# A change to a kernel

A Trainium2 kernel in Tile. Each change is traced through the code before it is run; then its result is given, and at the end why.

## The inputs

The reference program's inputs, by name, type and shape:

~~~text
x: float32 [4, 512, 512]
ctx_1024: float32 [4, 512, 256]
L0_attn_Wqkv_w: float32 [4096, 512]
L0_attn_Wqkv_b: float32 [4096]
L0_attn_lambda_q1: float32 [128]
L0_attn_lambda_k1: float32 [128]
L0_attn_lambda_q2: float32 [128]
L0_attn_lambda_k2: float32 [128]
L0_attn_subln_w: float32 [256]
L0_attn_out_w: float32 [512, 2048]
L0_attn_out_b: float32 [512]
L0_xattn_in_proj_w: float32 [512, 256]
L0_xattn_conv_w: float32 [512, 1, 4]
L0_xattn_conv_b: float32 [512]
L0_xattn_x_proj_w: float32 [48, 512]
L0_xattn_dt_proj_w: float32 [512, 16]
L0_xattn_dt_proj_b: float32 [512]
L0_xattn_A_log: float32 [512, 16]
L0_xattn_D: float32 [512]
L0_ffn_sw1: float32 [256, 512]
L0_ffn_swg: float32 [256, 512]
L0_ffn_sw2: float32 [512, 256]
L0_ffn_rw1: float32 [16, 256, 128]
L0_ffn_rwg: float32 [16, 256, 128]
L0_ffn_rw2: float32 [16, 128, 256]
L0_ffn_Wg: float32 [16, 512]
L0_ffn_Wdown: float32 [128, 512]
L0_ffn_Wup: float32 [512, 128]
L0_ffn_biases: float32 [16]
~~~

## The kernel

This version passes the check below.

~~~python
import math
from contextlib import ExitStack
import concourse.bass as bass
import concourse.tile as tile
from concourse import mybir
from concourse.masks import make_causal_mask, make_identity
from concourse._compat import with_exitstack
F32 = mybir.dt.float32
AF = mybir.ActivationFunctionType
ALU = mybir.AluOpType
AX = mybir.AxisListType
PSUM = bass.MemoryType.PSUM
DRAM = bass.MemoryType.DRAM
P = 128
B, S, HID = 4, 512, 512
NT = S // P
NH, NG, HD = 8, 4, 128
LAMBDA_INIT = 0.8 - 0.6 * math.exp(-0.3 * 1)
EPS = 1e-5
CTX, DI, NST, DTR, KC = 256, 512, 16, 16, 4
ND = DI // P
LAT, FH, NE, SCALE = 128, 256, 16, 2.5
NEG = -1e30
AHEAD = 1200
PER_UNIT, PER_EXPERT = 54 / 160, 19 / 37
def hurried(tc, steps, ahead):
    while True:
        with tc.high_priority(offset=ahead):
            try:
                next(steps)
            except StopIteration:
                return
        yield
def beside(main, side, per_main):
    owed = 0.0
    for _ in main:
        owed += per_main
        while owed >= 1:
            next(side, None)
            owed -= 1
@with_exitstack
def decoder_kernel(
    ctx: ExitStack,
    tc: tile.TileContext,
    x, xT, ctxT,
    wqkvT, bqkv, bv, lam4, subln, owT, ob,
    inT, convw, convb, xpT, dtT, dtb, alog, dskip,
    sw1T, swgT, sw2T, rw1T, rwgT, rw2T, wgT, wdT, wuT, gbias,
    out,
):
    nc = tc.nc
    const = ctx.enter_context(tc.tile_pool(name="const", bufs=1))
    small = ctx.enter_context(tc.tile_pool(name="small", bufs=4))
    dram = ctx.enter_context(tc.tile_pool(name="scratch", bufs=1, space=DRAM))
    sp = ctx.enter_context(tc.tile_pool(name="scan", bufs=1))
    wk_ = ctx.enter_context(tc.tile_pool(name="work", bufs=2))
    wp = ctx.enter_context(tc.tile_pool(name="weights", bufs=1))
    ps_s = ctx.enter_context(tc.tile_pool(name="ps_s", bufs=3, space=PSUM))
    ps_t = ctx.enter_context(tc.tile_pool(name="ps_t", bufs=1, space=PSUM))
    ps_o = ctx.enter_context(tc.tile_pool(name="ps_o", bufs=1, space=PSUM))
    ps_m = ctx.enter_context(tc.tile_pool(name="ps_m", bufs=2, space=PSUM))
    ps_x = ctx.enter_context(tc.tile_pool(name="ps_x", bufs=1, space=PSUM))
    def load(pool, shape, src, tag, name=None, bufs=None):
        t = pool.tile(shape, F32, tag=tag, name=name or tag, bufs=bufs)
        nc.sync.dma_start(out=t, in_=src)
        return t
    ident = const.tile([P, P], F32, tag="ident", name="ident")
    make_identity(nc, ident)
    mhalf = const.tile([P, NT], F32, tag="mhalf", name="mhalf")
    nc.gpsimd.memset(mhalf, -0.5)
    one = const.tile([P, 1], F32, tag="one", name="one")
    nc.gpsimd.memset(one, 1.0)
    res = [const.tile([P, NT, HID], F32, tag=f"res{b}", name=f"res{b}") for b in range(B)]
    bc_d = [dram.tile([2, NST, S], F32, tag=f"bc{b}", name=f"bc_d{b}") for b in range(B)]
    y_d = [dram.tile([P, ND, S], F32, tag=f"y{b}", name=f"y_d{b}") for b in range(B)]
    w_dr = [dram.tile([NE, S], F32, tag=f"w{b}", name=f"w_dr{b}") for b in range(B)]
    das = [const.tile([P, 2, S], F32, tag=f"da{k}", name=f"da{k}") for k in range(3)]
    for t in das:
        nc.gpsimd.memset(t[:, 1, 0:1], 0.0)
    def layernorm(src, dst):
        st = small.tile([P, NT, 6], F32, tag="ln_st", name="ln_st")
        mv = small.tile([P, NT, 2], F32, tag="ln_mv", name="ln_mv")
        ve = small.tile([P, NT], F32, tag="ln_ve", name="ln_ve")
        rs = small.tile([P, NT], F32, tag="ln_rs", name="ln_rs")
        nb = small.tile([P, NT], F32, tag="ln_nb", name="ln_nb")
        for i in range(NT):
            nc.vector.bn_stats(out=st[:, i, :], in_=src[:, i, :])
            nc.vector.bn_aggr(out=mv[:, i, :], in_=st[:, i, :])
        nc.vector.tensor_scalar(ve, mv[:, :, 1], EPS, None, ALU.add)
        nc.gpsimd.tensor_tensor(rs, ve, mhalf, ALU.pow)
        nc.vector.scalar_tensor_tensor(nb, mv[:, :, 0], -1.0, rs, ALU.mult, ALU.mult)
        for i in range(NT):
            nc.scalar.activation(
                dst[:, i, :], src[:, i, :], AF.Identity, bias=nb[:, i : i + 1], scale=rs[:, i : i + 1]
            )
    def load_qkv(g):
        q = slice(g * 512, (g + 1) * 512)
        k = slice(2048 + g * 256, 2048 + (g + 1) * 256)
        v = slice(3072 + g * 256, 3072 + (g + 1) * 256)
        wk = load(wp, [P, 4, 256], wqkvT[:, k].rearrange("(c p) n -> p c n", p=P), "wk")
        wv = load(wp, [P, 4, 256], wqkvT[:, v].rearrange("(c p) n -> p c n", p=P), "wv")
        wq = load(wp, [P, 4, 512], wqkvT[:, q].rearrange("(c p) n -> p c n", p=P), "wq")
        return wq, wk, wv
    def load_ow(g):
        return load(wp, [P, 4, HID], owT[g * 512 : (g + 1) * 512, :].rearrange("(c p) n -> p c n", p=P), "ow")
    def load_xT(b):
        return load(wk_, [P, 4, S], xT[b].rearrange("(c p) t -> p c t", p=P), "t8", "xT", bufs=1)
    xT0 = load_xT(0)
    w0 = load_qkv(0)
    bq = load(const, [P, 32], bqkv, "bq")
    w_in = load(const, [P, 2, DI], inT.rearrange("(c p) n -> p c n", p=P), "w_in")
    cw = load(const, [P, ND, KC], convw, "cw")
    cb = load(const, [P, ND], convb, "cb")
    cT0 = load(sp, [P, 2, S], ctxT[0].rearrange("(c p) t -> p c t", p=P), "pair", "cT", bufs=2)
    bvb = load(const, [P, NG * 256], bv.partition_broadcast(P), "bvb")
    w_xp = load(const, [P, ND, 48], xpT.rearrange("(c p) n -> p c n", p=P), "w_xp")
    w_dt = load(const, [DTR, DI], dtT, "w_dt")
    db = load(const, [P, ND], dtb, "db")
    dsk = load(const, [P, ND], dskip, "dsk")
    a_neg = load(const, [P, ND, NST], alog, "a_neg")
    nc.scalar.activation(a_neg, a_neg, AF.Exp)
    nc.vector.tensor_scalar(a_neg, a_neg, -1.0, None, ALU.mult)
    sub = load(const, [P, 2], subln, "sub")
    nc.vector.tensor_scalar(sub, sub, 1.0 - LAMBDA_INIT, None, ALU.mult)
    lt = load(sp, [P, 4 * HD], lam4.partition_broadcast(P), "xm", "lt", bufs=2)
    lt = lt.rearrange("p (a c d) -> p a c d", a=2, c=2)
    lp = sp.tile([P, 2, HD], F32, tag="xm", name="lp", bufs=2)
    ls = const.tile([P, 2], F32, tag="ls", name="ls")
    nlam = const.tile([P, 1], F32, tag="nlam", name="nlam")
    nc.vector.tensor_tensor(lp, lt[:, :, 0, :], lt[:, :, 1, :], ALU.mult)
    nc.vector.tensor_reduce(ls, lp, AX.X, ALU.add)
    nc.scalar.activation(ls, ls, AF.Exp)
    nc.vector.tensor_tensor(nlam, ls[:, 1:2], ls[:, 0:1], ALU.subtract)
    nc.vector.tensor_scalar(nlam, nlam, -LAMBDA_INIT, None, ALU.add)
    mask = const.tile([P, S], F32, tag="mask", name="mask")
    nc.gpsimd.memset(mask[:, : S - P], 0.0)
    make_causal_mask(nc, mask[:, S - P :], NEG)
    obb = load(wk_, [P, HID], ob.partition_broadcast(P), "pT", "obb")
    for b in range(B):
        nc.sync.dma_start(out=res[b], in_=x[b].rearrange("(i p) d -> p i d", p=P))
        nc.gpsimd.tensor_tensor(res[b], res[b], obb.unsqueeze(1).to_broadcast([P, NT, HID]), ALU.add)
    qk_scale = HD ** -0.5
    def project_T(dst, w, n, xTb, col):
        ps = ps_m.tile([P, S], F32, tag="mm", name="ps_qk")
        for c in range(4):
            nc.tensor.matmul(
                ps, lhsT=w[:, c, n * P : (n + 1) * P], rhs=xTb[:, c, :], start=(c == 0), stop=(c == 3)
            )
        nc.scalar.activation(dst, ps, AF.Identity, bias=bq[:, col : col + 1])
    def attention():
        for g in range(NG):
            wq, wk, wv = w0 if g == 0 else load_qkv(g)
            ow = load_ow(g)
            for b in range(B):
                xTb = xT0 if g == 0 and b == 0 else load_xT(b)
                kT = wk_.tile([P, 2, S], F32, tag="kT", name="kT")
                for c in range(2):
                    project_T(kT[:, c, :], wk, c, xTb, 16 + g * 2 + c)
                v = wk_.tile([P, NT, 256], F32, tag="v", name="v")
                for i in range(NT):
                    ps = ps_m.tile([P, S], F32, tag="mm", name="ps_v")
                    for c in range(4):
                        nc.tensor.matmul(
                            ps[:, :256], lhsT=xTb[:, c, i * P : (i + 1) * P], rhs=wv[:, c, :],
                            start=(c == 0), stop=(c == 3),
                        )
                    nc.vector.tensor_tensor(
                        v[:, i, :], ps[:, :256], bvb[:, g * 256 : (g + 1) * 256], ALU.add
                    )
                yield
                qTs = []
                for hh in range(2):
                    qT = wk_.tile([P, 2, S], F32, tag="qT", name="qT")
                    for c in range(2):
                        project_T(qT[:, c, :], wq, hh * 2 + c, xTb, (g * 2 + hh) * 2 + c)
                    qTs.append(qT)
                oTs = []
                for hh in range(2):
                    qT = qTs[hh]
                    o = wk_.tile([P, NT, 256], F32, tag="o", name="o")
                    ms = small.tile([P, NT], F32, tag="ms", name="ms")
                    for i in range(NT):
                        w = (i + 1) * P
                        nm = small.tile([P, 2], F32, tag="nm", name="nm")
                        sm = small.tile([P, 2], F32, tag="sm", name="sm")
                        e = wk_.tile([P, 2, S], F32, tag="e", name="e")
                        for c in range(2):
                            s = ps_s.tile([P, S], F32, tag="s", name="s")
                            nc.tensor.matmul(
                                s[:, :w], lhsT=qT[:, c, i * P : w], rhs=kT[:, c, :w], start=True, stop=True
                            )
                            nc.vector.tensor_tensor_reduce(
                                out=e[:, c, :w], in0=s[:, :w], in1=mask[:, S - w :], scale=-qk_scale, scalar=3e38,
                                op0=ALU.add, op1=ALU.min, accum_out=nm[:, c : c + 1],
                            )
                            nc.scalar.activation(
                                e[:, c, :w], e[:, c, :w], AF.Exp, bias=nm[:, c : c + 1], scale=-1.0,
                                accum_out=sm[:, c : c + 1],
                            )
                        rl = small.tile([P, 2], F32, tag="rl", name="rl")
                        cf = small.tile([P, 1], F32, tag="cf", name="cf")
                        nc.vector.reciprocal(rl, sm)
                        nc.vector.scalar_tensor_tensor(
                            cf, sm[:, 0:1], nlam, rl[:, 1:2], ALU.mult, ALU.mult
                        )
                        nc.vector.scalar_tensor_tensor(
                            e[:, 0, :w], e[:, 1, :w], cf, e[:, 0, :w], ALU.mult, ALU.add
                        )
                        pt = ps_t.tile([P, S], F32, tag="tr", name="pt")
                        for j in range(i + 1):
                            nc.tensor.transpose(
                                pt[:, j * P : (j + 1) * P], e[:, 0, j * P : (j + 1) * P], ident
                            )
                        pT = wk_.tile([P, S], F32, tag="pT", name="pT")
                        nc.scalar.copy(pT[:, :w], pt[:, :w])
                        po = ps_o.tile([P, 256], F32, tag="po", name="po")
                        for j in range(i + 1):
                            nc.tensor.matmul(
                                po, lhsT=pT[:, j * P : (j + 1) * P], rhs=v[:, j, :],
                                start=(j == 0), stop=(j == i),
                            )
                        nc.scalar.activation(o[:, i, :], po, AF.Copy, scale=rl[:, 0:1])
                        sq = wk_.tile([P, 256], F32, tag="sq", name="sq", bufs=1)
                        nc.scalar.activation(sq, o[:, i, :], AF.Square, accum_out=ms[:, i : i + 1])
                        yield
                    rs = small.tile([P, NT], F32, tag="rs", name="rs")
                    nc.vector.tensor_scalar(ms, ms, 1.0 / 256, EPS, ALU.mult, ALU.add)
                    nc.gpsimd.tensor_tensor(rs, ms, mhalf, ALU.pow)
                    for i in range(NT):
                        nc.scalar.activation(o[:, i, :], o[:, i, :], AF.Copy, scale=rs[:, i : i + 1])
                    oT = wk_.tile([P, 2, S], F32, tag="oT", name="oT")
                    for c in range(2):
                        pt = ps_t.tile([P, S], F32, tag="tr", name="pt_o")
                        for i in range(NT):
                            nc.tensor.transpose(
                                pt[:, i * P : (i + 1) * P], o[:, i, c * P : (c + 1) * P], ident
                            )
                        nc.scalar.activation(oT[:, c, :], pt, AF.Copy, scale=sub[:, c : c + 1])
                    oTs.append(oT)
                for i in range(NT):
                    ps = ps_m.tile([P, HID], F32, tag="mm", name="ps_out")
                    for c in range(4):
                        nc.tensor.matmul(
                            ps, lhsT=oTs[c // 2][:, c % 2, i * P : (i + 1) * P], rhs=ow[:, c, :],
                            start=(c == 0), stop=(c == 3),
                        )
                    nc.vector.tensor_tensor(res[b][:, i, :], res[b][:, i, :], ps, ALU.add)
                if g == NG - 1:
                    layernorm(res[b], res[b])
                yield
    def scan():
        turn = 0
        for b in range(B):
            cT = cT0 if b == 0 else load(
                sp, [P, 2, S], ctxT[b].rearrange("(c p) t -> p c t", p=P), "pair", "cT", bufs=2
            )
            y = sp.tile([P, ND, S], F32, tag="y", name="y")
            dt = sp.tile([P, ND, S], F32, tag="dt", name="dt")
            du = sp.tile([P, ND, S], F32, tag="du", name="du")
            for d in range(ND):
                ps = ps_x.tile([P, S], F32, tag="x", name="ps_in")
                for c in range(2):
                    nc.tensor.matmul(
                        ps, lhsT=w_in[:, c, d * P : (d + 1) * P], rhs=cT[:, c, :], start=(c == 0), stop=(c == 1)
                    )
                xm = sp.tile([P, S + KC - 1], F32, tag="xm", name="xm", bufs=2)
                nc.gpsimd.memset(xm[:, : KC - 1], 0.0)
                nc.scalar.copy(xm[:, KC - 1 :], ps)
                cv = dt[:, d, :]
                nc.vector.tensor_scalar(
                    cv, xm[:, :S], cw[:, d, 0:1], cb[:, d : d + 1], ALU.mult, ALU.add
                )
                for k in range(1, KC):
                    nc.vector.scalar_tensor_tensor(
                        cv, xm[:, k : k + S], cw[:, d, k : k + 1], cv, ALU.mult, ALU.add
                    )
            yield
            nc.scalar.activation(du, dt, AF.Sigmoid)
            nc.gpsimd.tensor_tensor(y, dt, du, ALU.mult)
            ps = ps_x.tile([P, S], F32, tag="x", name="ps_x")
            for d in range(ND):
                nc.tensor.matmul(
                    ps[:48, :], lhsT=w_xp[:, d, :], rhs=y[:, d, :], start=(d == 0), stop=(d == ND - 1)
                )
            xd = sp.tile([48, S], F32, tag="xd", name="xd")
            nc.scalar.copy(xd, ps[:48, :])
            nc.sync.dma_start(out=bc_d[b].rearrange("t n l -> (t n) l"), in_=xd[DTR:48, :])
            yield
            low = []
            for d in range(ND):
                ps = ps_x.tile([P, S], F32, tag="x", name="ps_dt")
                nc.tensor.matmul(
                    ps, lhsT=w_dt[:, d * P : (d + 1) * P], rhs=xd[:DTR, :], start=True, stop=True
                )
                t = du[:, d, :]
                nc.scalar.activation(t, ps, AF.Abs, bias=db[:, d : d + 1])
                nc.vector.tensor_scalar(dt[:, d, :], ps, db[:, d : d + 1], 0.0, ALU.add, ALU.max)
                nc.scalar.activation(t, t, AF.Exp, scale=-1.0)
                if d % 2 == 0:
                    low.append(sp.tile([P, 2, S], F32, tag="h", name="lo", bufs=3))
                lo = low[-1][:, d % 2, :]
                nc.vector.tensor_scalar(lo, t, 1.0, -1.0, ALU.add, ALU.add)
                nc.vector.tensor_tensor(lo, t, lo, ALU.subtract)
            nc.scalar.activation(du, du, AF.Ln, bias=one)
            for d in range(ND):
                nc.gpsimd.tensor_tensor(du[:, d, :], du[:, d, :], low[d // 2][:, d % 2, :], ALU.add)
                nc.gpsimd.tensor_tensor(dt[:, d, :], dt[:, d, :], du[:, d, :], ALU.add)
                nc.gpsimd.tensor_tensor(du[:, d, :], dt[:, d, :], y[:, d, :], ALU.mult)
                nc.vector.tensor_scalar(y[:, d, :], y[:, d, :], dsk[:, d : d + 1], None, ALU.mult)
            for n in range(NST):
                bc = sp.tile([P, 2, S], F32, tag="pair", name="bc", bufs=2)
                nc.sync.dma_start(out=bc, in_=bc_d[b][:, n, :].partition_broadcast(P))
                for d in range(0, ND, 2):
                    h = sp.tile([P, 2, S], F32, tag="h", name="h", bufs=3)
                    nc.vector.tensor_tensor(
                        h, du[:, d : d + 2, :], bc[:, 0:1, :].to_broadcast([P, 2, S]), ALU.mult
                    )
                    da = das[turn % 3]
                    turn += 1
                    nc.scalar.activation(da[:, 0, :], dt[:, d, :], AF.Exp, scale=a_neg[:, d, n : n + 1])
                    nc.scalar.activation(
                        da[:, 1, 1:], dt[:, d + 1, 1:], AF.Exp, scale=a_neg[:, d + 1, n : n + 1]
                    )
                    hf = h.rearrange("p a t -> p (a t)")
                    nc.vector.tensor_tensor_scan(
                        hf, da.rearrange("p a t -> p (a t)"), hf, 0.0, ALU.mult, ALU.add
                    )
                    nc.vector.tensor_tensor(h, h, bc[:, 1:2, :].to_broadcast([P, 2, S]), ALU.mult)
                    nc.vector.tensor_tensor(y[:, d : d + 2, :], y[:, d : d + 2, :], h, ALU.add)
                yield
            nc.sync.dma_start(out=y_d[b], in_=y)
    def glu(pg, ph, dst):
        r = wk_.tile([P, S], F32, tag="e", name="relu")
        nc.scalar.activation(r, pg, AF.Relu)
        nc.scalar.activation(r, r, AF.Square)
        nc.vector.tensor_tensor(dst, r, ph, ALU.mult)
    def prologue(b):
        yb = load(wk_, [P, ND, S], y_d[b], "t8", "yb", bufs=1)
        for i in range(NT):
            sg = wk_.tile([P, HID], F32, tag="pT", name="sg")
            nc.scalar.activation(sg, res[b][:, i, :], AF.Sigmoid)
            nc.gpsimd.tensor_tensor(sg, sg, res[b][:, i, :], ALU.mult)
            nc.vector.tensor_tensor(yb[:, i, :], yb[:, i, :], sg, ALU.mult)
        for i in range(NT):
            pt = ps_t.tile([P, HID], F32, tag="tr", name="pt_y")
            for d in range(ND):
                nc.tensor.transpose(pt[:, d * P : (d + 1) * P], yb[:, d, i * P : (i + 1) * P], ident)
            nc.vector.tensor_tensor(res[b][:, i, :], res[b][:, i, :], pt, ALU.add)
        layernorm(res[b], res[b])
        x2T = wk_.tile([P, 4, S], F32, tag="t8", name="x2T", bufs=1)
        for c in range(4):
            pt = ps_t.tile([P, S], F32, tag="tr", name="pt_x")
            for i in range(NT):
                nc.tensor.transpose(pt[:, i * P : (i + 1) * P], res[b][:, i, c * P : (c + 1) * P], ident)
            nc.scalar.copy(x2T[:, c, :], pt)
        pl = ps_m.tile([P, S], F32, tag="mm", name="ps_gate")
        for i in range(NT):
            for c in range(4):
                nc.tensor.matmul(
                    pl[:, i * NE : (i + 1) * NE], lhsT=x2T[:, c, i * P : (i + 1) * P], rhs=w_g[:, c, :],
                    start=(c == 0), stop=(c == 3),
                )
        pr = small.tile([P, NT, NE], F32, tag="pr", name="pr")
        nc.scalar.activation(pr.rearrange("p i e -> p (i e)"), pl[:, : NT * NE], AF.Sigmoid)
        sc = small.tile([P, NT, NE], F32, tag="sc", name="sc")
        nc.vector.tensor_tensor(sc, pr, gb.unsqueeze(1).to_broadcast([P, NT, NE]), ALU.add)
        m8 = small.tile([P, NT, 8], F32, tag="m8", name="m8")
        rp = small.tile([P, NT, NE], F32, tag="rp", name="rp")
        for i in range(NT):
            nc.vector.max(out=m8[:, i, :], in_=sc[:, i, :])
            nc.vector.match_replace(
                out=rp[:, i, :], in_to_replace=m8[:, i, :], in_values=sc[:, i, :], imm_value=-3e38
            )
        nc.vector.tensor_tensor(rp, rp, sc, ALU.not_equal)
        nc.vector.tensor_tensor(pr, pr, rp, ALU.mult)
        sp_ = small.tile([P, NT], F32, tag="sp", name="sp")
        nc.vector.tensor_reduce(sp_, pr, AX.X, ALU.add)
        nc.vector.reciprocal(sp_, sp_)
        nc.vector.scalar_tensor_tensor(
            pr, pr, SCALE, sp_.unsqueeze(2).to_broadcast([P, NT, NE]), ALU.mult, ALU.mult
        )
        pt = ps_t.tile([P, S], F32, tag="tr", name="pt_w")
        for i in range(NT):
            nc.tensor.transpose(pt[:NE, i * P : (i + 1) * P], pr[:, i, :], ident)
        wT = wk_.tile([NE, S], F32, tag="sq", name="wT", bufs=1)
        nc.scalar.copy(wT, pt[:NE, :])
        nc.sync.dma_start(out=w_dr[b], in_=wT)
        ps = ps_m.tile([P, S], F32, tag="mm", name="ps_lat")
        for c in range(4):
            nc.tensor.matmul(ps, lhsT=w_d[:, c, :], rhs=x2T[:, c, :], start=(c == 0), stop=(c == 3))
        xl = wk_.tile([P, S], F32, tag="kT", name="xl")
        nc.scalar.copy(xl, ps)
        sh = wk_.tile([P, 2, S], F32, tag="v", name="sh")
        for k in range(2):
            pg = ps_s.tile([P, S], F32, tag="s", name="pg_s")
            for c in range(4):
                nc.tensor.matmul(
                    pg, lhsT=w_sg[:, c, k * P : (k + 1) * P], rhs=x2T[:, c, :], start=(c == 0), stop=(c == 3)
                )
            ph = ps_s.tile([P, S], F32, tag="s", name="ph_s")
            for c in range(4):
                nc.tensor.matmul(
                    ph, lhsT=w_s1[:, c, k * P : (k + 1) * P], rhs=x2T[:, c, :], start=(c == 0), stop=(c == 3)
                )
            glu(pg, ph, sh[:, k, :])
        return xl, sh
    sc_steps = scan()
    beside(hurried(tc, attention(), AHEAD), sc_steps, PER_UNIT)
    w_g = load(wp, [P, 4, NE], wgT.rearrange("(c p) n -> p c n", p=P), "w_g")
    gb = load(wp, [P, NE], gbias.partition_broadcast(P), "gb")
    w_d = load(wp, [P, 4, LAT], wdT.rearrange("(c p) n -> p c n", p=P), "w_d")
    w_sg = load(wp, [P, 4, FH], swgT.rearrange("(c p) n -> p c n", p=P), "wk", "w_sg")
    w_s1 = load(wp, [P, 4, FH], sw1T.rearrange("(c p) n -> p c n", p=P), "wv", "w_s1")
    w_s2 = load(wp, [P, 2, HID], sw2T.rearrange("(c p) n -> p c n", p=P), "wq", "w_s2")
    w_u = load(wp, [P, HID], wuT, "ow", "w_u")
    def feed():
        ahead = prologue(0)
        yield
        for b in range(B):
            xl, sh = ahead
            pa = ps_o.tile([P, S], F32, tag="po", name="pa")
            for e in range(NE):
                if e == NE // 4 and b + 1 < B:
                    ahead = prologue(b + 1)
                w_e = wp.tile([P, 3, FH], F32, tag="w_e", name="w_e", bufs=2)
                nc.sync.dma_start(out=w_e[:, 0, :], in_=rwgT[:, e, :])
                nc.sync.dma_start(out=w_e[:, 1, :], in_=rw1T[:, e, :])
                nc.sync.dma_start(out=w_e[:, 2, :].rearrange("p (k n) -> p k n", k=2), in_=rw2T[:, e, :, :])
                wb = wk_.tile([P, S], F32, tag="qT", name="wb")
                nc.sync.dma_start(out=wb, in_=w_dr[b][e, :].partition_broadcast(P))
                xw = wk_.tile([P, S], F32, tag="oT", name="xw")
                nc.gpsimd.tensor_tensor(xw, xl, wb, ALU.mult)
                for k in range(2):
                    pg = ps_s.tile([P, S], F32, tag="s", name="pg")
                    nc.tensor.matmul(pg, lhsT=w_e[:, 0, k * P : (k + 1) * P], rhs=xl, start=True, stop=True)
                    ph = ps_s.tile([P, S], F32, tag="s", name="ph")
                    nc.tensor.matmul(ph, lhsT=w_e[:, 1, k * P : (k + 1) * P], rhs=xw, start=True, stop=True)
                    ht = wk_.tile([P, S], F32, tag="o", name="ht")
                    glu(pg, ph, ht)
                    nc.tensor.matmul(
                        pa, lhsT=w_e[:, 2, k * LAT : (k + 1) * LAT], rhs=ht,
                        start=(e == 0 and k == 0), stop=(e == NE - 1 and k == 1),
                    )
                yield
            aT = wk_.tile([P, S], F32, tag="pT", name="aT")
            nc.scalar.copy(aT, pa)
            for i in range(NT):
                po = ps_m.tile([P, HID], F32, tag="mm", name="ps_y")
                for k in range(2):
                    nc.tensor.matmul(
                        po, lhsT=sh[:, k, i * P : (i + 1) * P], rhs=w_s2[:, k, :], start=(k == 0), stop=False
                    )
                nc.tensor.matmul(po, lhsT=aT[:, i * P : (i + 1) * P], rhs=w_u, start=False, stop=True)
                nc.vector.tensor_tensor(res[b][:, i, :], res[b][:, i, :], po, ALU.add)
            layernorm(res[b], res[b])
            nc.sync.dma_start(out=out[b].rearrange("(i p) d -> p i d", p=P), in_=res[b])
            yield
    beside(hurried(tc, feed(), AHEAD), sc_steps, PER_EXPERT)
def _layout(i):
    import numpy as np
    def cols(a, *shape):
        a = np.asarray(a).reshape(-1, P, *shape)
        return np.swapaxes(a, 0, 1)
    d = {
        "x": i["x"],
        "xT": np.swapaxes(i["x"], 1, 2),
        "ctxT": np.swapaxes(i["ctx_1024"], 1, 2),
        "wqkvT": i["L0_attn_Wqkv_w"].T,
        "bqkv": cols(i["L0_attn_Wqkv_b"]),
        "bv": i["L0_attn_Wqkv_b"][3072:],
        "lam4": np.concatenate([i[f"L0_attn_lambda_{n}"] for n in ("q1", "k1", "q2", "k2")]),
        "subln": cols(i["L0_attn_subln_w"]),
        "owT": i["L0_attn_out_w"].T,
        "ob": i["L0_attn_out_b"],
        "inT": i["L0_xattn_in_proj_w"].T,
        "convw": cols(i["L0_xattn_conv_w"], KC),
        "convb": cols(i["L0_xattn_conv_b"]),
        "xpT": i["L0_xattn_x_proj_w"].T,
        "dtT": i["L0_xattn_dt_proj_w"].T,
        "dtb": cols(i["L0_xattn_dt_proj_b"]),
        "alog": cols(i["L0_xattn_A_log"], NST),
        "dskip": cols(i["L0_xattn_D"]),
        "sw1T": i["L0_ffn_sw1"].T,
        "swgT": i["L0_ffn_swg"].T,
        "sw2T": i["L0_ffn_sw2"].T,
        "rw1T": i["L0_ffn_rw1"].transpose(2, 0, 1),
        "rwgT": i["L0_ffn_rwg"].transpose(2, 0, 1),
        "rw2T": i["L0_ffn_rw2"].reshape(NE, LAT, 2, P).transpose(3, 0, 2, 1),
        "wgT": i["L0_ffn_Wg"].T,
        "wdT": i["L0_ffn_Wdown"].T,
        "wuT": i["L0_ffn_Wup"].T,
        "gbias": i["L0_ffn_biases"],
    }
    return {k: np.ascontiguousarray(v) for k, v in d.items()}
def kernel(**inputs):
    import numpy as _np
    import concourse.bacc as _bacc
    from concourse.bass_utils import run_bass_kernel_spmd as _run
    nc = _bacc.Bacc("TRN2", target_bir_lowering=False, num_devices=1)
    arrays, args = {}, []
    for name, a in _layout({k: _np.asarray(v) for k, v in inputs.items()}).items():
        arrays[f"in_{name}_dram"] = a
        args.append(
            nc.dram_tensor(f"in_{name}_dram", a.shape, mybir.dt.from_np(a.dtype), kind="ExternalInput").ap()
        )
    args.append(nc.dram_tensor("out_0_dram", (B, S, HID), F32, kind="ExternalOutput").ap())
    with tile.TileContext(nc) as tc:
        decoder_kernel(tc, *args)
    r = _run(nc, [arrays], core_ids=[0])
    return r.results[0]["out_0_dram"]
~~~

## The check

Each version is built for the chip and then run in the instruction-level simulator with its race detector on. The run must end, and the outputs must be finite and agree with the reference within bounds. A version can fail by a data race, a semaphore race, a deadlock, NaN or inf, wrong values, a read of memory that it has not written, or a refusal by the build. The simulator fills memory that was never written with NaN and refuses most reads of bytes that still belong to an earlier tile. Tile gives a tile its slot at its first write; tiles of one tag take their slots in the order in which the code first writes them, while other ready work may be reordered; a deadlock over slots is found when the kernel is built.

## Change 1, to the kernel above

~~~diff
--- before.py
+++ after.py
@@ -21,20 +21,21 @@
 ND = DI // P
 LAT, FH, NE, SCALE = 128, 256, 16, 2.5
 NEG = -1e30
-AHEAD = 1200
-PER_UNIT, PER_EXPERT = 54 / 160, 19 / 37
+AHEAD = 600
+STEPS = 1 + 8 * (NG * B - 1) + 2
+SHARE = (54 / STEPS, 19 / 38)
 def hurried(tc, steps, ahead):
     while True:
         with tc.high_priority(offset=ahead):
             try:
-                next(steps)
+                k = next(steps)
             except StopIteration:
                 return
-        yield
-def beside(main, side, per_main):
+        yield k
+def beside(main, side, share):
     owed = 0.0
-    for _ in main:
-        owed += per_main
+    for k in main:
+        owed += share[k]
         while owed >= 1:
             next(side, None)
             owed -= 1
@@ -56,10 +57,9 @@
     wk_ = ctx.enter_context(tc.tile_pool(name="work", bufs=2))
     wp = ctx.enter_context(tc.tile_pool(name="weights", bufs=1))
     ps_s = ctx.enter_context(tc.tile_pool(name="ps_s", bufs=3, space=PSUM))
-    ps_t = ctx.enter_context(tc.tile_pool(name="ps_t", bufs=1, space=PSUM))
+    ps_t = ctx.enter_context(tc.tile_pool(name="ps_t", bufs=2, space=PSUM))
     ps_o = ctx.enter_context(tc.tile_pool(name="ps_o", bufs=1, space=PSUM))
     ps_m = ctx.enter_context(tc.tile_pool(name="ps_m", bufs=2, space=PSUM))
-    ps_x = ctx.enter_context(tc.tile_pool(name="ps_x", bufs=1, space=PSUM))
     def load(pool, shape, src, tag, name=None, bufs=None):
         t = pool.tile(shape, F32, tag=tag, name=name or tag, bufs=bufs)
         nc.sync.dma_start(out=t, in_=src)
@@ -74,7 +74,7 @@
     bc_d = [dram.tile([2, NST, S], F32, tag=f"bc{b}", name=f"bc_d{b}") for b in range(B)]
     y_d = [dram.tile([P, ND, S], F32, tag=f"y{b}", name=f"y_d{b}") for b in range(B)]
     w_dr = [dram.tile([NE, S], F32, tag=f"w{b}", name=f"w_dr{b}") for b in range(B)]
-    das = [const.tile([P, 2, S], F32, tag=f"da{k}", name=f"da{k}") for k in range(3)]
+    das = [const.tile([P, 2, S], F32, tag=f"da{k}", name=f"da{k}") for k in range(2)]
     for t in das:
         nc.gpsimd.memset(t[:, 1, 0:1], 0.0)
     def layernorm(src, dst):
@@ -93,26 +93,28 @@
             nc.scalar.activation(
                 dst[:, i, :], src[:, i, :], AF.Identity, bias=nb[:, i : i + 1], scale=rs[:, i : i + 1]
             )
-    def load_qkv(g):
-        q = slice(g * 512, (g + 1) * 512)
+    def load_kv(g):
         k = slice(2048 + g * 256, 2048 + (g + 1) * 256)
         v = slice(3072 + g * 256, 3072 + (g + 1) * 256)
         wk = load(wp, [P, 4, 256], wqkvT[:, k].rearrange("(c p) n -> p c n", p=P), "wk")
         wv = load(wp, [P, 4, 256], wqkvT[:, v].rearrange("(c p) n -> p c n", p=P), "wv")
-        wq = load(wp, [P, 4, 512], wqkvT[:, q].rearrange("(c p) n -> p c n", p=P), "wq")
-        return wq, wk, wv
+        bvb = load(wp, [P, 256], bv[g * 256 : (g + 1) * 256].partition_broadcast(P), "bvb")
+        return wk, wv, bvb
+    def load_q(g):
+        q = slice(g * 512, (g + 1) * 512)
+        return load(wp, [P, 4, 512], wqkvT[:, q].rearrange("(c p) n -> p c n", p=P), "wq")
     def load_ow(g):
         return load(wp, [P, 4, HID], owT[g * 512 : (g + 1) * 512, :].rearrange("(c p) n -> p c n", p=P), "ow")
     def load_xT(b):
         return load(wk_, [P, 4, S], xT[b].rearrange("(c p) t -> p c t", p=P), "t8", "xT", bufs=1)
     xT0 = load_xT(0)
-    w0 = load_qkv(0)
+    kv0 = load_kv(0)
+    wq0 = load_q(0)
     bq = load(const, [P, 32], bqkv, "bq")
     w_in = load(const, [P, 2, DI], inT.rearrange("(c p) n -> p c n", p=P), "w_in")
     cw = load(const, [P, ND, KC], convw, "cw")
     cb = load(const, [P, ND], convb, "cb")
     cT0 = load(sp, [P, 2, S], ctxT[0].rearrange("(c p) t -> p c t", p=P), "pair", "cT", bufs=2)
-    bvb = load(const, [P, NG * 256], bv.partition_broadcast(P), "bvb")
     w_xp = load(const, [P, ND, 48], xpT.rearrange("(c p) n -> p c n", p=P), "w_xp")
     w_dt = load(const, [DTR, DI], dtT, "w_dt")
     db = load(const, [P, ND], dtb, "db")
@@ -140,6 +142,7 @@
         nc.sync.dma_start(out=res[b], in_=x[b].rearrange("(i p) d -> p i d", p=P))
         nc.gpsimd.tensor_tensor(res[b], res[b], obb.unsqueeze(1).to_broadcast([P, NT, HID]), ALU.add)
     qk_scale = HD ** -0.5
+    po2 = ps_o.tile([P, 2, 256], F32, tag="po", name="po")
     def project_T(dst, w, n, xTb, col):
         ps = ps_m.tile([P, S], F32, tag="mm", name="ps_qk")
         for c in range(4):
@@ -147,106 +150,161 @@
                 ps, lhsT=w[:, c, n * P : (n + 1) * P], rhs=xTb[:, c, :], start=(c == 0), stop=(c == 3)
             )
         nc.scalar.activation(dst, ps, AF.Identity, bias=bq[:, col : col + 1])
+    class Unit:
+        def __init__(self, u):
+            self.g, self.b = u // B, u % B
+    def project_k(u, c):
+        if c == 0:
+            u.kT = wk_.tile([P, 2, S], F32, tag="kT", name="kT")
+        project_T(u.kT[:, c, :], u.wk, c, u.xT, 16 + u.g * 2 + c)
+    def project_v(u, half):
+        if half == 0:
+            u.v = wk_.tile([P, NT, 256], F32, tag="v", name="v")
+        for i in (2 * half, 2 * half + 1):
+            ps = ps_m.tile([P, S], F32, tag="mm", name="ps_v")
+            for c in range(4):
+                nc.tensor.matmul(
+                    ps[:, :256], lhsT=u.xT[:, c, i * P : (i + 1) * P], rhs=u.wv[:, c, :],
+                    start=(c == 0), stop=(c == 3),
+                )
+            nc.vector.tensor_tensor(u.v[:, i, :], ps[:, :256], u.bvb, ALU.add)
+    def project_q(u, hh, c):
+        if c == 0:
+            u.qT[hh] = wk_.tile([P, 2, S], F32, tag="qT", name="qT")
+        project_T(u.qT[hh][:, c, :], u.wq, hh * 2 + c, u.xT, (u.g * 2 + hh) * 2 + c)
+    def softmax(u, hh, i):
+        w = (i + 1) * P
+        if i == 0:
+            u.l1[hh] = small.tile([P, NT], F32, tag="l1", name="l1")
+        nm = small.tile([P, 2], F32, tag="nm", name="nm")
+        l2 = small.tile([P, 1], F32, tag="l2", name="l2")
+        e = wk_.tile([P, 2, S], F32, tag="e", name="e", bufs=3)
+        sums = (u.l1[hh][:, i : i + 1], l2)
+        for c in range(2):
+            s = ps_s.tile([P, S], F32, tag="s", name="s")
+            nc.tensor.matmul(
+                s[:, :w], lhsT=u.qT[hh][:, c, i * P : w], rhs=u.kT[:, c, :w], start=True, stop=True
+            )
+            nc.vector.tensor_tensor_reduce(
+                out=e[:, c, :w], in0=s[:, :w], in1=mask[:, S - w :], scale=-qk_scale, scalar=3e38,
+                op0=ALU.add, op1=ALU.min, accum_out=nm[:, c : c + 1],
+            )
+            nc.scalar.activation(
+                e[:, c, :w], e[:, c, :w], AF.Exp, bias=nm[:, c : c + 1], scale=-1.0, accum_out=sums[c]
+            )
+        cf = small.tile([P, 1], F32, tag="cf", name="cf")
+        nc.vector.reciprocal(l2, l2)
+        nc.vector.scalar_tensor_tensor(cf, sums[0], nlam, l2, ALU.mult, ALU.mult)
+        nc.vector.scalar_tensor_tensor(e[:, 0, :w], e[:, 1, :w], cf, e[:, 0, :w], ALU.mult, ALU.add)
+        return u, hh, i, e
+    def values(u, hh, i, e):
+        w = (i + 1) * P
+        if i == 0:
+            u.o[hh] = wk_.tile([P, NT, 256], F32, tag="o", name="o")
+            u.ms[hh] = small.tile([P, NT], F32, tag="ms", name="ms")
+        pt = ps_t.tile([P, S], F32, tag="tr", name="pt")
+        for j in range(i + 1):
+            nc.tensor.transpose(pt[:, j * P : (j + 1) * P], e[:, 0, j * P : (j + 1) * P], ident)
+        pT = wk_.tile([P, S], F32, tag="pT", name="pT")
+        nc.scalar.copy(pT[:, :w], pt[:, :w])
+        po = po2[:, i % 2, :]
+        for j in range(i + 1):
+            nc.tensor.matmul(
+                po, lhsT=pT[:, j * P : (j + 1) * P], rhs=u.v[:, j, :], start=(j == 0), stop=(j == i)
+            )
+        nc.scalar.copy(u.o[hh][:, i, :], po)
+        sq = wk_.tile([P, 256], F32, tag="sq", name="sq", bufs=1)
+        nc.scalar.activation(sq, po, AF.Square, accum_out=u.ms[hh][:, i : i + 1])
+        if i == NT - 1:
+            l1, ms = u.l1[hh], u.ms[hh]
+            rs = small.tile([P, NT], F32, tag="rs", name="rs")
+            nc.vector.scalar_tensor_tensor(rs, l1, EPS, l1, ALU.mult, ALU.mult)
+            nc.vector.scalar_tensor_tensor(ms, ms, 1.0 / 256, rs, ALU.mult, ALU.add)
+            nc.gpsimd.tensor_tensor(rs, ms, mhalf, ALU.pow)
+            for k in range(NT):
+                nc.scalar.activation(u.o[hh][:, k, :], u.o[hh][:, k, :], AF.Copy, scale=rs[:, k : k + 1])
+    def turn_o(u, hh):
+        oT = wk_.tile([P, 2, S], F32, tag="oT", name="oT")
+        for c in range(2):
+            pt = ps_t.tile([P, S], F32, tag="tr", name="pt_o")
+            for i in range(NT):
+                nc.tensor.transpose(
+                    pt[:, i * P : (i + 1) * P], u.o[hh][:, i, c * P : (c + 1) * P], ident
+                )
+            nc.scalar.activation(oT[:, c, :], pt, AF.Copy, scale=sub[:, c : c + 1])
+        u.oT[hh] = oT
+    def project_out(u, i):
+        ps = ps_m.tile([P, HID], F32, tag="mm", name="ps_out")
+        for c in range(4):
+            nc.tensor.matmul(
+                ps, lhsT=u.oT[c // 2][:, c % 2, i * P : (i + 1) * P], rhs=u.ow[:, c, :],
+                start=(c == 0), stop=(c == 3),
+            )
+        nc.vector.tensor_tensor(res[u.b][:, i, :], res[u.b][:, i, :], ps, ALU.add)
+        if i == NT - 1 and u.g == NG - 1:
+            layernorm(res[u.b], res[u.b])
     def attention():
-        for g in range(NG):
-            wq, wk, wv = w0 if g == 0 else load_qkv(g)
-            ow = load_ow(g)
-            for b in range(B):
-                xTb = xT0 if g == 0 and b == 0 else load_xT(b)
-                kT = wk_.tile([P, 2, S], F32, tag="kT", name="kT")
-                for c in range(2):
-                    project_T(kT[:, c, :], wk, c, xTb, 16 + g * 2 + c)
-                v = wk_.tile([P, NT, 256], F32, tag="v", name="v")
-                for i in range(NT):
-                    ps = ps_m.tile([P, S], F32, tag="mm", name="ps_v")
-                    for c in range(4):
-                        nc.tensor.matmul(
-                            ps[:, :256], lhsT=xTb[:, c, i * P : (i + 1) * P], rhs=wv[:, c, :],
-                            start=(c == 0), stop=(c == 3),
-                        )
-                    nc.vector.tensor_tensor(
-                        v[:, i, :], ps[:, :256], bvb[:, g * 256 : (g + 1) * 256], ALU.add
-                    )
-                yield
-                qTs = []
-                for hh in range(2):
-                    qT = wk_.tile([P, 2, S], F32, tag="qT", name="qT")
-                    for c in range(2):
-                        project_T(qT[:, c, :], wq, hh * 2 + c, xTb, (g * 2 + hh) * 2 + c)
-                    qTs.append(qT)
-                oTs = []
-                for hh in range(2):
-                    qT = qTs[hh]
-                    o = wk_.tile([P, NT, 256], F32, tag="o", name="o")
-                    ms = small.tile([P, NT], F32, tag="ms", name="ms")
-                    for i in range(NT):
-                        w = (i + 1) * P
-                        nm = small.tile([P, 2], F32, tag="nm", name="nm")
-                        sm = small.tile([P, 2], F32, tag="sm", name="sm")
-                        e = wk_.tile([P, 2, S], F32, tag="e", name="e")
-                        for c in range(2):
-                            s = ps_s.tile([P, S], F32, tag="s", name="s")
-                            nc.tensor.matmul(
-                                s[:, :w], lhsT=qT[:, c, i * P : w], rhs=kT[:, c, :w], start=True, stop=True
-                            )
-                            nc.vector.tensor_tensor_reduce(
-                                out=e[:, c, :w], in0=s[:, :w], in1=mask[:, S - w :], scale=-qk_scale, scalar=3e38,
-                                op0=ALU.add, op1=ALU.min, accum_out=nm[:, c : c + 1],
-                            )
-                            nc.scalar.activation(
-                                e[:, c, :w], e[:, c, :w], AF.Exp, bias=nm[:, c : c + 1], scale=-1.0,
-                                accum_out=sm[:, c : c + 1],
-                            )
-                        rl = small.tile([P, 2], F32, tag="rl", name="rl")
-                        cf = small.tile([P, 1], F32, tag="cf", name="cf")
-                        nc.vector.reciprocal(rl, sm)
-                        nc.vector.scalar_tensor_tensor(
-                            cf, sm[:, 0:1], nlam, rl[:, 1:2], ALU.mult, ALU.mult
-                        )
-                        nc.vector.scalar_tensor_tensor(
-                            e[:, 0, :w], e[:, 1, :w], cf, e[:, 0, :w], ALU.mult, ALU.add
-                        )
-                        pt = ps_t.tile([P, S], F32, tag="tr", name="pt")
-                        for j in range(i + 1):
-                            nc.tensor.transpose(
-                                pt[:, j * P : (j + 1) * P], e[:, 0, j * P : (j + 1) * P], ident
-                            )
-                        pT = wk_.tile([P, S], F32, tag="pT", name="pT")
-                        nc.scalar.copy(pT[:, :w], pt[:, :w])
-                        po = ps_o.tile([P, 256], F32, tag="po", name="po")
-                        for j in range(i + 1):
-                            nc.tensor.matmul(
-                                po, lhsT=pT[:, j * P : (j + 1) * P], rhs=v[:, j, :],
-                                start=(j == 0), stop=(j == i),
-                            )
-                        nc.scalar.activation(o[:, i, :], po, AF.Copy, scale=rl[:, 0:1])
-                        sq = wk_.tile([P, 256], F32, tag="sq", name="sq", bufs=1)
-                        nc.scalar.activation(sq, o[:, i, :], AF.Square, accum_out=ms[:, i : i + 1])
-                        yield
-                    rs = small.tile([P, NT], F32, tag="rs", name="rs")
-                    nc.vector.tensor_scalar(ms, ms, 1.0 / 256, EPS, ALU.mult, ALU.add)
-                    nc.gpsimd.tensor_tensor(rs, ms, mhalf, ALU.pow)
-                    for i in range(NT):
-                        nc.scalar.activation(o[:, i, :], o[:, i, :], AF.Copy, scale=rs[:, i : i + 1])
-                    oT = wk_.tile([P, 2, S], F32, tag="oT", name="oT")
-                    for c in range(2):
-                        pt = ps_t.tile([P, S], F32, tag="tr", name="pt_o")
-                        for i in range(NT):
-                            nc.tensor.transpose(
-                                pt[:, i * P : (i + 1) * P], o[:, i, c * P : (c + 1) * P], ident
-                            )
-                        nc.scalar.activation(oT[:, c, :], pt, AF.Copy, scale=sub[:, c : c + 1])
-                    oTs.append(oT)
-                for i in range(NT):
-                    ps = ps_m.tile([P, HID], F32, tag="mm", name="ps_out")
-                    for c in range(4):
-                        nc.tensor.matmul(
-                            ps, lhsT=oTs[c // 2][:, c % 2, i * P : (i + 1) * P], rhs=ow[:, c, :],
-                            start=(c == 0), stop=(c == 3),
-                        )
-                    nc.vector.tensor_tensor(res[b][:, i, :], res[b][:, i, :], ps, ALU.add)
-                if g == NG - 1:
-                    layernorm(res[b], res[b])
+        NU = NG * B
+        def begin(n):
+            u = Unit(n)
+            u.qT, u.o, u.ms, u.l1, u.oT = {}, {}, {}, {}, {}
+            u.xT = xT0 if n == 0 else load_xT(u.b)
+            if u.b == 0:
+                u.wk, u.wv, u.bvb = kv0 if n == 0 else load_kv(u.g)
+            else:
+                p = units[n - 1]
+                u.wk, u.wv, u.bvb = p.wk, p.wv, p.bvb
+            return u
+        def weights_q(n):
+            u = units[n]
+            u.wq = (wq0 if n == 0 else load_q(u.g)) if u.b == 0 else units[n - 1].wq
+        units = {0: begin(0)}
+        u = units[0]
+        project_k(u, 0)
+        project_k(u, 1)
+        weights_q(0)
+        project_q(u, 0, 0)
+        project_q(u, 0, 1)
+        project_v(u, 0)
+        project_v(u, 1)
+        yield
+        waiting = []
+        for n in range(NU + 1):
+            u = units.get(n)
+            p = units.get(n - 1)
+            q = None
+            for t in range(8):
+                hh, i = divmod(t, NT)
+                if u is not None:
+                    waiting.append(softmax(u, hh, i))
+                    if t == 0:
+                        project_q(u, 1, 0)
+                        project_q(u, 1, 1)
+                    if n + 1 < NU:
+                        if t == 1:
+                            q = units[n + 1] = begin(n + 1)
+                        elif t in (2, 3):
+                            project_k(q, t - 2)
+                        elif t in (4, 5):
+                            project_v(q, t - 4)
+                        elif t in (6, 7):
+                            if t == 6:
+                                weights_q(n + 1)
+                            project_q(q, 0, t - 6)
+                while waiting and (len(waiting) > 2 or u is None):
+                    values(*waiting.pop(0))
+                    if u is None:
+                        break
+                if t == 3 and p is not None:
+                    turn_o(p, 1)
+                    p.ow = load_ow(p.g) if p.b == 0 else units[n - 2].ow
+                if t in (4, 5, 6) and p is not None:
+                    for i in {4: (0,), 5: (1,), 6: (2, 3)}[t]:
+                        project_out(p, i)
+                if t == 7 and u is not None:
+                    turn_o(u, 0)
+                if u is None and t > 6:
+                    break
                 yield
     def scan():
         turn = 0
@@ -258,7 +316,7 @@
             dt = sp.tile([P, ND, S], F32, tag="dt", name="dt")
             du = sp.tile([P, ND, S], F32, tag="du", name="du")
             for d in range(ND):
-                ps = ps_x.tile([P, S], F32, tag="x", name="ps_in")
+                ps = ps_m.tile([P, S], F32, tag="mm", name="ps_in")
                 for c in range(2):
                     nc.tensor.matmul(
                         ps, lhsT=w_in[:, c, d * P : (d + 1) * P], rhs=cT[:, c, :], start=(c == 0), stop=(c == 1)
@@ -277,7 +335,7 @@
             yield
             nc.scalar.activation(du, dt, AF.Sigmoid)
             nc.gpsimd.tensor_tensor(y, dt, du, ALU.mult)
-            ps = ps_x.tile([P, S], F32, tag="x", name="ps_x")
+            ps = ps_m.tile([P, S], F32, tag="mm", name="ps_x")
             for d in range(ND):
                 nc.tensor.matmul(
                     ps[:48, :], lhsT=w_xp[:, d, :], rhs=y[:, d, :], start=(d == 0), stop=(d == ND - 1)
@@ -288,7 +346,7 @@
             yield
             low = []
             for d in range(ND):
-                ps = ps_x.tile([P, S], F32, tag="x", name="ps_dt")
+                ps = ps_m.tile([P, S], F32, tag="mm", name="ps_dt")
                 nc.tensor.matmul(
                     ps, lhsT=w_dt[:, d * P : (d + 1) * P], rhs=xd[:DTR, :], start=True, stop=True
                 )
@@ -315,7 +373,7 @@
                     nc.vector.tensor_tensor(
                         h, du[:, d : d + 2, :], bc[:, 0:1, :].to_broadcast([P, 2, S]), ALU.mult
                     )
-                    da = das[turn % 3]
+                    da = das[turn % 2]
                     turn += 1
                     nc.scalar.activation(da[:, 0, :], dt[:, d, :], AF.Exp, scale=a_neg[:, d, n : n + 1])
                     nc.scalar.activation(
@@ -330,11 +388,11 @@
                 yield
             nc.sync.dma_start(out=y_d[b], in_=y)
     def glu(pg, ph, dst):
-        r = wk_.tile([P, S], F32, tag="e", name="relu")
+        r = wk_.tile([P, S], F32, tag="e", name="relu", bufs=3)
         nc.scalar.activation(r, pg, AF.Relu)
         nc.scalar.activation(r, r, AF.Square)
         nc.vector.tensor_tensor(dst, r, ph, ALU.mult)
-    def prologue(b):
+    def prologue(b, w_sg, w_s1):
         yb = load(wk_, [P, ND, S], y_d[b], "t8", "yb", bufs=1)
         for i in range(NT):
             sg = wk_.tile([P, HID], F32, tag="pT", name="sg")
@@ -382,7 +440,7 @@
         pt = ps_t.tile([P, S], F32, tag="tr", name="pt_w")
         for i in range(NT):
             nc.tensor.transpose(pt[:NE, i * P : (i + 1) * P], pr[:, i, :], ident)
-        wT = wk_.tile([NE, S], F32, tag="sq", name="wT", bufs=1)
+        wT = wk_.tile([NE, S], F32, tag="pT", name="wT")
         nc.scalar.copy(wT, pt[:NE, :])
         nc.sync.dma_start(out=w_dr[b], in_=wT)
         ps = ps_m.tile([P, S], F32, tag="mm", name="ps_lat")
@@ -404,25 +462,27 @@
                 )
             glu(pg, ph, sh[:, k, :])
         return xl, sh
-    sc_steps = scan()
-    beside(hurried(tc, attention(), AHEAD), sc_steps, PER_UNIT)
     w_g = load(wp, [P, 4, NE], wgT.rearrange("(c p) n -> p c n", p=P), "w_g")
     gb = load(wp, [P, NE], gbias.partition_broadcast(P), "gb")
     w_d = load(wp, [P, 4, LAT], wdT.rearrange("(c p) n -> p c n", p=P), "w_d")
-    w_sg = load(wp, [P, 4, FH], swgT.rearrange("(c p) n -> p c n", p=P), "wk", "w_sg")
-    w_s1 = load(wp, [P, 4, FH], sw1T.rearrange("(c p) n -> p c n", p=P), "wv", "w_s1")
-    w_s2 = load(wp, [P, 2, HID], sw2T.rearrange("(c p) n -> p c n", p=P), "wq", "w_s2")
-    w_u = load(wp, [P, HID], wuT, "ow", "w_u")
+    def shared_weights():
+        w_sg = load(wp, [P, 4, FH], swgT.rearrange("(c p) n -> p c n", p=P), "wk", "w_sg")
+        w_s1 = load(wp, [P, 4, FH], sw1T.rearrange("(c p) n -> p c n", p=P), "wv", "w_s1")
+        w_s2 = wp.tile([P, 3, HID], F32, tag="wq", name="w_s2")
+        nc.sync.dma_start(out=w_s2[:, :2, :], in_=sw2T.rearrange("(c p) n -> p c n", p=P))
+        nc.sync.dma_start(out=w_s2[:, 2, :], in_=wuT)
+        return w_sg, w_s1, w_s2
     def feed():
-        ahead = prologue(0)
-        yield
+        w_sg, w_s1, w_s2 = shared_weights()
+        ahead = prologue(0, w_sg, w_s1)
+        yield 1
         for b in range(B):
             xl, sh = ahead
-            pa = ps_o.tile([P, S], F32, tag="po", name="pa")
+            pa = ps_t.tile([P, S], F32, tag="tr", name="pa")
             for e in range(NE):
                 if e == NE // 4 and b + 1 < B:
-                    ahead = prologue(b + 1)
-                w_e = wp.tile([P, 3, FH], F32, tag="w_e", name="w_e", bufs=2)
+                    ahead = prologue(b + 1, w_sg, w_s1)
+                w_e = wp.tile([P, 3, FH], F32, tag="w_e", name="w_e", bufs=3)
                 nc.sync.dma_start(out=w_e[:, 0, :], in_=rwgT[:, e, :])
                 nc.sync.dma_start(out=w_e[:, 1, :], in_=rw1T[:, e, :])
                 nc.sync.dma_start(out=w_e[:, 2, :].rearrange("p (k n) -> p k n", k=2), in_=rw2T[:, e, :, :])
@@ -441,7 +501,7 @@
                         pa, lhsT=w_e[:, 2, k * LAT : (k + 1) * LAT], rhs=ht,
                         start=(e == 0 and k == 0), stop=(e == NE - 1 and k == 1),
                     )
-                yield
+                yield 1
             aT = wk_.tile([P, S], F32, tag="pT", name="aT")
             nc.scalar.copy(aT, pa)
             for i in range(NT):
@@ -450,12 +510,20 @@
                     nc.tensor.matmul(
                         po, lhsT=sh[:, k, i * P : (i + 1) * P], rhs=w_s2[:, k, :], start=(k == 0), stop=False
                     )
-                nc.tensor.matmul(po, lhsT=aT[:, i * P : (i + 1) * P], rhs=w_u, start=False, stop=True)
+                nc.tensor.matmul(po, lhsT=aT[:, i * P : (i + 1) * P], rhs=w_s2[:, 2, :], start=False, stop=True)
                 nc.vector.tensor_tensor(res[b][:, i, :], res[b][:, i, :], po, ALU.add)
             layernorm(res[b], res[b])
             nc.sync.dma_start(out=out[b].rearrange("(i p) d -> p i d", p=P), in_=res[b])
-            yield
-    beside(hurried(tc, feed(), AHEAD), sc_steps, PER_EXPERT)
+            yield 1
+    def work():
+        att, ffn = attention(), feed()
+        for _ in range(STEPS):
+            next(att)
+            yield 0
+        for k in ffn:
+            yield k
+            next(att, None)
+    beside(hurried(tc, work(), AHEAD), scan(), SHARE)
 def _layout(i):
     import numpy as np
     def cols(a, *shape):
~~~

### Trace

1. The hunks in order.
 - Pacing: `AHEAD` becomes 600, `STEPS = 1 + 8 * (NG * B - 1) + 2` and `SHARE = (54 / STEPS, 19 / 38)`.
 - PSUM: `ps_t` goes 1→2 and `ps_x` is removed; the scan takes tag "mm" of `ps_m`.
 - SBUF: `das` goes 3→2, `bvb` becomes per group in `wp`, "e" goes 2→3, "w_e" goes 2→3, and `wT` moves from "sq" to "pT".
 - `po2` is one [P,2,256] PSUM tile for all units.
 - Attention is rewritten as `Unit` pieces, a software pipeline with a lag of two softmaxes. The normalisation uses `l1`.
 - `pa` moves from "po" to "tr", and `w_u` becomes the third row of `w_s2`.
 - `work()` interleaves the end of attention with `feed()`.

2. PSUM space. The banks are 3 + 2 + 1 + 2 = 8, and the Trainium skill gives 8 banks of 2 KiB per partition. `po2` is 2×256×4 = 2048 bytes, exactly one bank. It fits.

3. Does `start` on one half of `po2` damage the other? The skill's PSUM page says a first matmul clears the bits of the whole bank, not the data. Group i ends at `j == i` before group i+1 starts, and matmuls complete in program order. No two groups are open together, so the finished half keeps its data. ACT reads beside PE writes are in one tile, and Tile orders same-bank accesses of two engines within a tensor.

4. Algebra. `o` now holds raw sums. `rs = EPS*l1*l1`, then `ms/256 + rs`, then power −0.5. Multiplying the normalised form through by `l1` gives the same quotient. `cf = l1*nlam/l2` is the old factor. Values agree.

5. SBUF. Growth is one "e" slot (4 KiB) and one "w_e" slot (3 KiB). Savings are one `da` (4 KiB), 3 KiB of `bvb`, and 1 KiB of "sq". The net is about −1 KiB, with small tiles besides.

6. Scan pace. 123 steps at 54/123 give about 54 calls. `y_d[3]` is written in call 73 (4×18 yields, then one). `prologue(3)` comes after 1+17+17+4 = 39 feed yields, which add 19.5, so 73 calls are done. A half call of margin remains, enough against rounding.

7. Where does attention stop when feed begins? Call 1 is the initial yield, and call 2+8n+t is slot (n,t). Call 123 is n=15, t=1. `work()` then goes: feed step 1 (`shared_weights`, `prologue(0)`), attention n=15 t=2, feed step 2 (b=0, e=0), attention n=15 t=3, and so on. Tags "wk", "wv", "wq" and "t8" have no later attention reader: n+1<NU is false at n=15, and `project_q(u, 1, ...)` ran at t=0. Those reuses are closed.

8. Steady state of the lag. At the third softmax `len(waiting) > 2` pops one, so three "e" tiles are live at most, matching `bufs=3`. "kT" is 2 (units n and n+1). "qT" at t=6: `qT[1]` of n and `qT[0]` of n+1, which is 2. "o" at t=2: `o` of (n−1,1) and `o` of (n,0), which is 2. All are full but legal while attention runs alone.

9. The tail with feed: "qT". At feed step 2, `wb = wk_.tile([P, S], F32, tag="qT", name="wb")` needs a slot. `qT` of (15,0) is still to be read by `softmax(15,0,3)` at t=3, and `qT` of (15,1) by the softmaxes at t=4..7. Both lie in later code, so `wb` waits for `softmax(15,0,3)`. Could that softmax run ahead of feed step 2? It writes `s = ps_s.tile([P, S], F32, tag="s", name="s")`. In tag "s" the tiles `pg` and `ph` of e=0 are first written before it in code. `ph`'s first write is the matmul with `rhs=xw`; `xw` is made from `xl` and `wb`. Hence wb → softmax(15,0,3) → slot order in "s" → ph → xw → wb. A closed cycle.

10. Could the other "qT" slot break it? It belongs to (15,1), whose readers come even later and also need "s". No. Priority does not help, since first writes of one tag keep code order and both sides run inside `hurried`.

11. The same place in tag "o". After t=2, `values(15,0,0)` has written `o` of (15,0), and `o` of (14,1) waits for `turn_o(p, 1)` at t=3. `ht` of e=0 needs an "o" slot. `turn_o` writes `pt_o` in "tr", after `pa` in code; `pa`'s first write is the matmul with `rhs=ht`. So ht → turn_o(14,1) → pa → ht: a second, independent cycle.

12. Tags "kT" and "v" are also tight: `prologue(1)` runs at feed step 6, before the t=7 softmax, with `kT(15)`, `xl(0)` and the new `xl(1)` on two slots. Unlike steps 9 and 11, this is not traced to a cycle, and it comes later.

13. Remaining places. `das` with two buffers only delays writes by the tracked reads; `da[:, 1, 0:1]` stays 0.0 because the Exp writes `1:`. `w_s2` at 3×512 fits the 4×512 slot. `units[n - 2].ow` exists whenever `p.b != 0`. Scan tiles in "mm" are each drained within their own step.

14. Weighing. Arithmetic, banks, space and pacing close. The slot cycles of steps 9 and 11 do not depend on timing and come before any execution, so the build is expected to report a deadlock over slots.

Verdict before the run: it deadlocks (chance of passing: 7 in 100).

### Result

The version deadlocked.

~~~text
DeadlockException: Deadlock detected!
Tile w_e_7021 (needed by I-7022, InstDMACopy from kernel.py::486) is waiting for a slot of tag 'w_e' (without tag= or offset=, a tile's tag is its name) of pool 'weights' (bufs=3); all of that tag's slots are held by w_e_6776, w_e_6842, w_e_6950.
Tile wb_6780 (needed by I-6781, InstDMACopy from kernel.py::490) is waiting for a slot of tag 'qT' of pool 'work' (bufs=2); all of that tag's slots are held by qT_6372, qT_6497.
Tile ps_x_7051 (needed by I-7052, InstMatmult from kernel.py::340) is waiting for a slot of tag 'mm' of pool 'ps_m' (bufs=2); all of that tag's slots are held by ps_out_6944, ps_out_7015.
If the tiles on a line above must be live at the same time, raise bufs= for their tag or give some of them another tag.
  line 575, in kernel: with tile.TileContext(nc) as tc:
~~~

## Trying a fix

Step 9 found it: wb_6780 waits in "qT" behind qT_6372 and qT_6497, whose softmaxes `next(att, None)` places after the expert. The w_e_7021 and ps_x_7051 lines are likely the jam behind it. The repair must finish attention before the first expert; this also removes steps 11 and 12.

~~~diff
--- before.py
+++ after.py
@@ -521,7 +521,8 @@
             next(att)
             yield 0
-        for k in ffn:
-            yield k
-            next(att, None)
+        yield next(ffn)
+        for _ in att:
+            yield 0
+        yield from ffn
     beside(hurried(tc, work(), AHEAD), scan(), SHARE)
 def _layout(i):
~~~

Only `shared_weights` and `prologue(0)` now precede the 13 remaining attention steps. They need "kT" and "v" slots whose unit 14 readers are past, the third "e" slot, and no "qT", "o" or "oT". Every expert comes after attention. Those 13 yields add 5.7 scan calls, so `y_d[3]` is written earlier than before. The remaining risk is a fault in values, a race or SBUF space that the deadlock hid; it looks small. Chance of passing: 86 in 100.

The patched version passed the check.

The patched version passed the check; it was not run on a chip. The pass confirms the cure: the build completes and the values agree. It leaves unproven how the "w_e" and "mm" lines arose, and each hunk of the change alone. The cause's "whose softmaxes" is too wide: for `qT_6372` only `softmax(15,0,3)` comes after e=0. The try's "must finish attention before the first expert" is too strong: the message also offers more `bufs=` or another tag, and neither was tried. Given up is the interleaving of experts with the last 13 attention steps; `prologue(0)` still precedes them.

## Why change 1 failed

The deciding rule is the check's: a tile gets its slot at its first write, and first writes within a tag keep code order. A ring through two tags therefore cannot be opened by priority or timing. In the kernel before the change the `wb` line was safe because attention's whole `beside` call preceded `feed()`, so every reader of a `qT` tile came before the first expert in code.

On a chip. The build stops while the instructions are being ordered, so no program exists and nothing reaches a chip.

The trace in hindsight. Step 9 decided it, and step 10 rightly closed the way out through the other slot. The call index 2+8n+t of step 7 gives n=15, t=1 for call 123, and the printed ids agree with the interleaving: `ps_out_6944` lies before `w_e_6950`, and `ps_out_7015` before `w_e_7021`.

The two `ps_out` tiles likely wait for `turn_o` of unit 14, whose `oT` comes after the `xw` of e=0 in tag "oT". The "w_e" slots hold e=0, 1 and 2 while e=3 waits.

The second cycle, of step 11, follows from the code, but the message does not name it. The patched version does not have it, since attention ends before the first `ht`. The doubt of step 12 was not tested by itself; in the patched version `prologue(1)` also comes after attention.

To carry over. When two phases that share pool tags are interleaved, list for each tag the tiles still to be read by the older phase, and check whether those readers need a slot of another tag in which the newer phase writes first. The ring closes when that write of the newer phase itself depends on a tile that waits for the older phase's slot.
